# A change to a kernel

A Trainium2 kernel in Tile for eight cores. Each change is traced through the code before it is run; then its result is given, and at the end why.

## The reference

~~~python
import numpy as np
import jax
import jax.numpy as jnp
def _softmax(x, axis=-1):
    return jax.nn.softmax(x, axis=axis)
def _gelu(x):
    return jax.nn.gelu(x, approximate=True)
def _silu(x):
    return jax.nn.silu(x)
def _sigmoid(x):
    return jax.nn.sigmoid(x)
def _layernorm(x, axis=-1, eps=1e-05):
    m = jnp.mean(x, axis=axis, keepdims=True)
    v = jnp.var(x, axis=axis, keepdims=True)
    return (x - m) / jnp.sqrt(v + eps)
def _scatter_add(tgt, idx, src, axis=0):
    return tgt.at[idx].add(src)
def _segment_sum(src, seg, n):
    return jax.ops.segment_sum(src, seg, n)
kernel_name = 'mk_rec_standalone_d1_rec_r8_cd14e1'
def setup_float32(seed: int=0):
    np.random.seed(seed)
    _w = jnp.asarray
    def _rec_inputs():
        import jax
        import jax.numpy as jnp
        _rk = jax.random.key(0)
        r_F = -7.10856e-05 + 0.999911 * jax.random.normal(jax.random.fold_in(_rk, 1), (2048, 64, 128), jnp.float32)
        return r_F
    r_F = _rec_inputs()
    def _L0_rec_setup():
        import jax, jax.numpy as jnp
        import numpy as np
        B, NF, D = (1024, 64, 128)
        key = jax.random.key(0)
        k1, k2, k3, k4 = jax.random.split(key, 4)
        F = jax.random.normal(k1, (B, NF, D), dtype=jnp.float32)
        W = jax.random.normal(k2, (NF, NF, D), dtype=jnp.float32) * 0.05
        K_w = jax.random.normal(k3, (D, D), dtype=jnp.float32) * (1.0 / np.sqrt(D))
        Q_w = jax.random.normal(k4, (D, D), dtype=jnp.float32) * (1.0 / np.sqrt(D))
        return {'F': F, 'W': W, 'K_w': K_w, 'Q_w': Q_w}
    _L0_rec_all = _L0_rec_setup()
    _L0_rec_in = {k: v for k, v in _L0_rec_all.items() if k in ('W', 'K_w', 'Q_w')}
    del _L0_rec_all
    return {'r_F': r_F, 'L0_rec_W': _L0_rec_in['W'], 'L0_rec_K_w': _L0_rec_in['K_w'], 'L0_rec_Q_w': _L0_rec_in['Q_w']}
def reference_float32(r_F, L0_rec_W, L0_rec_K_w, L0_rec_Q_w):
    import jax
    import jax.numpy as jnp
    def _L0_rec_ref(F, W, K_w, Q_w):
        import jax, jax.numpy as jnp
        import numpy as np
        B, NF, D = (1024, 64, 128)
        Kf = jnp.einsum('bjd,ed->bje', F, K_w)
        S = jnp.einsum('bid,bjd->bij', F, Kf)
        out = jnp.einsum('bij,ijd->bid', S, W)
        out = out + jnp.einsum('bid,ed->bie', F, Q_w)
        return out
    y = _L0_rec_ref(r_F, L0_rec_W, L0_rec_K_w, L0_rec_Q_w)
    return y
_drawn_inputs = setup_float32
def setup_float32(seed=0):
    import zlib
    import numpy as np
    out = dict(_drawn_inputs(seed))
    spreads = {}
    factors = {}
    for name, (base, spread) in spreads.items():
        noise = np.random.default_rng([zlib.crc32(name.encode()), seed]).standard_normal(out[name].shape)
        drawn = base * np.exp(spread * noise) if base else spread * noise
        out[name] = jnp.asarray(drawn.astype(out[name].dtype))
    for name, factor in factors.items():
        out[name] = (out[name] * factor).astype(out[name].dtype)
    return out
def setup_inputs():
    return {k: jnp.asarray(v).astype(jnp.bfloat16) for k, v in setup_float32(0).items()}
def reference(**inputs):
    out = reference_float32(**{k: v.astype(jnp.float32) for k, v in inputs.items()})
    return jax.tree.map(lambda v: v.astype(jnp.bfloat16), out)
~~~

## The kernel

This version passes the check below.

~~~python
import contextlib
import numpy as np
from concourse import mybir
import concourse.bass as bass
from concourse.kernels.custom_comms.operand import get_peer_info
from concourse.libnrt import PhysicalAddress
from concourse.replica_groups import logical_to_physical_core_id
from concourse.masks import make_identity
BF = mybir.dt.bfloat16
F32 = mybir.dt.float32
ET = mybir.EngineType
NF, D = 64, 128
ROUNDS = [16] + [32] * 8 + [16]
NE = 3
NR = len(ROUNDS)
EARLY = sum(ROUNDS[:NE])
RU = 6
FBUFS = 2
FIRST = [(0, 0, 0), (0, 0, 1), (0, 2, 0), (0, 0, 4), (0, 1, 1), (0, 1, 4), (0, 2, 1),
         (0, 3, 0), (0, 2, 4), (0, 3, 1), (0, 3, 4), (1, 0, 0), (1, 1, 0),
         (1, 0, 1), (1, 2, 0), (1, 0, 4), (1, 1, 1), (1, 1, 4), (1, 2, 1), (2, 0, 0), (1, 2, 4)]
UNITS = [(r, slice(t, t + 8)) for r, nb in enumerate(ROUNDS) for t in range(0, nb // 2, 8)]
def ranks(r):
    return range(8) if r < NE else range(4, 8) if r == NR - 1 else range(1, 8)
def groups(u):
    return [(1, 4), (4, 8)] if u % RU < 3 and u < 2 * RU else [(max(1, ranks(UNITS[u][0])[0]), 8)]
def pieces(r, ts):
    cuts = [0, 2, 4, 6, 8] if r == 0 else [0, 2, 4, 8] if r == 1 and ts.start == 0 else [0, 4, 8] if r < 3 or (r, ts.start) == (3, 0) else [0, 8]
    return [slice(ts.start + a, ts.start + b) for a, b in zip(cuts, cuts[1:])]
def input_shard_spec():
    return {}
def diag(ap, step, n):
    l = [list(x) for x in ap.ap]
    return bass.AP(ap.tensor, ap.offset, l[:2] + [[step, n]] + l[2:])
def rank_pa(arm, rank):
    logical = arm.logical - arm.logical % 8 + rank
    phys = logical_to_physical_core_id(logical, arm.node_id_4)
    return PhysicalAddress.from_phys(phys, node_id=arm.node_id_4)
def batch0(rank, r):
    if r < NE:
        return 8 * sum(ROUNDS[:r]) + rank * ROUNDS[r]
    if r == NR - 1:
        return 8 * EARLY + (rank - 4) * ROUNDS[r]
    return 8 * EARLY + 4 * ROUNDS[-1] + 7 * sum(ROUNDS[NE:r]) + (rank - 1) * ROUNDS[r]
def rows(x, b0, nb):
    return x[b0:b0 + nb].rearrange("b (h t) d -> (b h) t d", t=nb // 2)
def kernel(tc, ins, outs):
    nc = tc.nc
    F, W, Kw, Qw = ins["r_F"], ins["L0_rec_W"], ins["L0_rec_K_w"], ins["L0_rec_Q_w"]
    out = outs[0]
    with contextlib.ExitStack() as es:
        E = es.enter_context
        const = E(tc.sbuf_pool(name="const", bufs=1))
        opool = E(tc.sbuf_pool(name="opool", bufs=1))
        work = E(tc.sbuf_pool(name="work", bufs=1))
        loads = E(tc.sbuf_pool(name="loads", bufs=1))
        rpool = E(tc.sbuf_pool(name="rpool", bufs=1))
        psum = E(tc.psum_pool(name="psum", bufs=1))
        osb = [opool.tile([128, nb // 2, D], BF, name=f"o{r}") for r, nb in enumerate(ROUNDS)]
        recv = [rpool.tile([128, 7, 8, D], BF, name=f"recv{k}") for k in range(RU)]
        wt = [const.tile([128, 16, D], BF, name=f"wt{k}") for k in range(2)]
        wsh = [const.tile([128, 2, D], BF, name=f"wsh{k}") for k in range(2)]
        ksb = const.tile([128, D], BF, name="ksb")
        qsb = const.tile([128, D], BF, name="qsb")
        qT = const.tile([128, D], BF, name="qT")
        ident = const.tile([128, 128], BF, name="ident")
        warm = const.tile([128, 512], BF, name="warm")
        scr = const.tile([128, 8], BF, name="scr")
        fts = {}
        def f_tile(r):
            T = ROUNDS[r] // 2
            bufs = 1 if T == 8 else FBUFS
            fts[r] = loads.tile([128, T, D], BF, name=f"f{T}", tag=f"f{T}", bufs=bufs)
        n_first = sum(1 for nb in ROUNDS[:NE] if nb == 16)
        for r in range(NE + 1):
            f_tile(r)
        pid = nc.scalar.partition_id()
        lsem = [tc.alloc_semaphore(f"ld{k}") for k in range(2)]
        def load_f(r):
            f_tile(r)
            n = ROUNDS[r]
            with tc.tile_critical(name=f"load{r}", done={(lsem[r % 2], 16): [fts[r]]}):
                nc.scalar.dma_start(
                    out=fts[r][:], in_=rows(F[bass.ds(pid * n + batch0(0, r), n)], 0, n),
                    cond=(pid != 0), cond_hint=True).then_inc(lsem[r % 2], 16)
        E(tc.manual_schedule())
        NU = len(UNITS)
        NC = NU - RU
        NP = sum(len(groups(u)) * len(pieces(*UNITS[u])) for u in range(RU))
        cc = E(tc.collective(replica_groups=[list(range(8))], shared_outs=[x[:] for x in recv] + [x[:] for x in wt],
                             sems=NP + RU + 3, alternate_barrier_sems=True))
        it = iter(cc.sems)
        rs = [[[next(it) for _ in groups(u)] for _ in pieces(*UNITS[u])] for u in range(RU)]
        for u in range(RU, NU):
            rs.append([rs[u - RU][-1][-len(groups(u)):]])
        cs = [next(it) for _ in range(RU)] * 2
        wsem = [next(it) for _ in range(2)]
        done = next(it)
        nc.gpsimd.dma_start(out=ksb[:], in_=Kw[:, :])
        make_identity(nc, ident[:])
        nc.vector.memset(warm[:], 0.0)
        nc.gpsimd.dma_start(out=qsb[:], in_=Qw[:, :])
        nc.scalar.copy(scr[:], warm[:, 0:8])
        st = {nb: [const.tile([128, 32, 128], BF, name=f"st{nb}_{k}") for k in range(nb // 16)] for nb in (16, 32)}
        nc.vector.memset(st[16][0][:], 0.0)
        nc.gpsimd.memset(st[32][0][:], 0.0)
        def after(x, y):
            tc.add_manual_dep(x.ins, y.ins.name, mybir.DependencyInfo(
                mybir.DependencyClass.Sync, mybir.DependencyReason.DATA))
        for arm in tc.SwitchCoreId([ET.SP], n=128):
            me = arm.logical % 8
            f0, f1 = (rows(F, batch0(me, r), ROUNDS[r]) for r in range(2))
            for h in range(2):
                nc.sync.dma_start(out=fts[0][:, h * 4:h * 4 + 4], in_=f0[:, h * 4:h * 4 + 4])
            for k in range(2):
                for h in range(2):
                    i0 = h * 32 + (me // 2) * 8 + k * 4 + (me % 2) * 2
                    last_shard = nc.sync.dma_start(out=wsh[k][h * 64:h * 64 + 64],
                                                   in_=W[i0:i0 + 2].rearrange("i j d -> j i d"))
                nc.sync.dma_start(out=fts[1][:, k * 8:k * 8 + 8], in_=f1[:, k * 8:k * 8 + 8])
        for k in range(2):
            inc = cc.remote_dma_broadcast_einops(wt[k][:].rearrange("p (r u) d -> p r (u d)", r=8),
                                                 wsh[k][:].rearrange("p u d -> p (u d)"),
                                                 remote_sem=wsem[k], repeat="R p f -> S p R f", local_sem=done)
            cc.wait_inc(wsem[k], inc, acquire=[wt[k][:]])
        nc.gpsimd.memset(st[32][1][:], 0.0)
        def evac(e, o, i):
            return nc.vector.tensor_copy(o, i) if e == 0 else nc.scalar.copy(o, i)
        pw = psum.tile([128, 512], F32, name="pw", tag="o1")
        def filler(n):
            for _ in range(n):
                nc.tensor.matmul(pw[:, 0:128], warm[:, 0:128], warm[:, 0:128], start=True, stop=True)
        ctx, left = {}, {}
        def begin(r):
            nb = ROUNDS[r]
            c = dict(nb=nb, T=nb // 2, nih=128 // nb, A=64 // nb, g={})
            c["ft"] = work.tile([128, nb, 64], BF, name="ft", tag="ft", bufs=3)
            c["ftc"] = c["ft"][:].rearrange("d b i -> d (b i)")
            c["ftf"] = c["ft"][:].rearrange("d b (h t) -> d (b h) t", t=c["T"])
            c["S"] = st[nb][r % len(st[nb])]
            ctx[r] = c
        def TR(r, k, tag=None):
            c = ctx[r]
            if r == 0:
                for h in range(2):
                    p = psum.tile([128, 4, 128], BF, name="pft", tag=f"{('ft', 's')[h]}{k}")
                    for t in range(2):
                        nc.tensor.transpose(p[:, t, :], fts[r][:, k * 4 + h * 2 + t, :], ident[:])
                    t0 = k * 4 + h * 2
                    evac(h, c["ftf"][:, :, t0:t0 + 2].rearrange("d p t -> d t p"), p[:, 0:2])
                return
            p = psum.tile([128, 4, 128], BF, name="pft", tag=tag or f"ft{k % 2}")
            for t in range(4):
                nc.tensor.transpose(p[:, t, :], fts[r][:, k * 4 + t, :], ident[:])
            evac(k % 2, c["ftf"][:, :, k * 4:k * 4 + 4].rearrange("d p t -> d t p"), p[:])
        def G(r, ch, tag=None):
            c = ctx[r]
            c["g"][ch] = g = work.tile([128, 512], BF, name="g", tag=f"g{ch % 2}", bufs=2)
            n = 256 if r == 0 else 512
            for h in range(512 // n):
                pg = psum.tile([128, n], F32, name="pg", tag=f"{('g', 'ft')[ch]}{h}" if r == 0 else tag or f"g{ch % 2}")
                b = ch * 512 + h * n
                nc.tensor.matmul(pg[:], ksb[:], c["ftc"][:, b:b + n], start=True, stop=True)
                evac(ch % 2 if r else h, g[:, h * n:(h + 1) * n], pg[:])
        def SS(r, ch, tag=None):
            c = ctx[r]
            A, T, nih, e, g = c["A"], c["T"], c["nih"], ch % 2, c["g"][ch]
            ps = psum.tile([128, 4, 128], F32, name="ps", tag=tag or f"s{e}")
            for q in range(4):
                b = ch * 512 + q * 128
                nc.tensor.matmul(ps[:, q, :], c["ftc"][:, b:b + 128], g[:, q * 128:q * 128 + 128],
                                 start=(q == 0), stop=(q == 3))
            n = T // (2 if r == 0 else 1)
            for t0 in range(0, T, n):
                for bp in range(2):
                    for ihp in range(2):
                        hs = slice(ihp * 64, ihp * 64 + 64)
                        c0 = bp * 64 + ihp * 32
                        src = ps[bp * 64:bp * 64 + 64, :, c0:c0 + 32].rearrange(
                            "p q (a t) -> p q a t", a=A)[:, :, :, t0:t0 + n]
                        b0 = ch * 8 + bp
                        base = c["S"][hs, t0 * A:(t0 + n) * A:A].rearrange("p t (b h) -> p h b t", h=nih)[
                            :, ihp * A, b0:ch * 8 + 8:2]
                        evac(e, diag(base, 128 + 1, A), src)
        def O(r, k, hs=None):
            c = ctx[r]
            A, T, S = c["A"], c["T"], c["S"]
            n = 2 if r == 0 or (r, k) == (1, 0) else 4
            for h in hs or range(4 // n):
                po = psum.tile([128, n, 128], F32, name="po", tag=f"o{(k + h + (n == 2 and r)) % 2}")
                t0 = k * 4 + h * n
                for t in range(n):
                    for a in range(A):
                        x = a * T + t0 + t
                        nc.tensor.matmul(po[:, t, :], S[:, (t0 + t) * A + a, :],
                                         wt[(x >> 2) & 1][:, (x >> 3) * 4 + (x & 3), :],
                                         start=(t == 0 and a == 0), stop=False)
                for t in range(n):
                    nc.tensor.matmul(po[:, t, :], c["ftf"][:, :, t0 + t], qT[:], start=False, stop=(t == n - 1))
                left[r, k, h] = evac(1 if (r, k) == (0, 1) else (k + h) % 2, osb[r][:, t0:t0 + n, :], po[:])
        def C(r):
            return ROUNDS[r] // 8
        def run(items):
            for x in items:
                x[0](*x[1:])
        def load(r):
            if NE < r < NR:
                load_f(r)
        def load_next(r):
            for arm in tc.SwitchCoreId([ET.SP], n=128):
                me = arm.logical % 8
                if me in ranks(r):
                    src = rows(F, batch0(me, r), ROUNDS[r])
                    n = 8 if me else 16
                    for t in range(0, 16, n):
                        ld = nc.sync.dma_start(out=fts[r][:, t:t + n], in_=src[:, t:t + n])
                        after(ld, left[r - 2, t // 8, 0] if me else last_shard)
        def q_transpose():
            pq = psum.tile([128, 128], BF, name="pq", tag="g0")
            nc.tensor.transpose(pq[:], qsb[:], ident[:])
            nc.vector.tensor_copy(qT[:], pq[:])
        run([(filler, 18), (begin, 0), (TR, 0, 0), (TR, 0, 1), (filler, 6),
             (G, 0, 0), (G, 0, 1), (filler, 4), (SS, 0, 0), (SS, 0, 1),
             (q_transpose,), (filler, 2), (begin, 1), (TR, 1, 0), (TR, 1, 1), (O, 0, 0),
             (TR, 1, 2, "g0"), (TR, 1, 3, "g1"), (O, 0, 1, [0]), (load_next, 2),
             (G, 1, 0, "ft0"), (G, 1, 1, "ft1"), (G, 1, 2), (G, 1, 3),
             (SS, 1, 0), (SS, 1, 1), (O, 0, 1, [1]), (SS, 1, 2, "ft0"), (SS, 1, 3, "ft1"),
             (begin, 2), (TR, 2, 0, "g0"), (TR, 2, 1, "g1"), (O, 1, 0), (TR, 2, 2), (TR, 2, 3), (O, 1, 1), (load_next, 3),
             (G, 2, 0), (G, 2, 1), (O, 1, 2), (SS, 2, 0), (SS, 2, 1), (G, 2, 2), (G, 2, 3), (O, 1, 3),
             (SS, 2, 2), (SS, 2, 3), (load, 4), (begin, 3), (TR, 3, 0), (TR, 3, 1), (O, 2, 0), (TR, 3, 2), (TR, 3, 3),
             (O, 2, 1), (G, 3, 0), (G, 3, 1), (begin, 4), (O, 2, 2), (SS, 3, 0), (SS, 3, 1), (G, 3, 2), (G, 3, 3),
             (TR, 4, 0), (TR, 4, 1), (O, 2, 3), (SS, 3, 2), (SS, 3, 3), (TR, 4, 2), (TR, 4, 3), (load, 5)])
        def has(f, r, k):
            if r < NR and k < C(r):
                f(r, k)
        for r in range(3, NR):
            if r + 2 < NR:
                begin(r + 2)
            O(r, 0)
            has(G, r + 1, 0), has(G, r + 1, 1)
            O(r, 1)
            has(O, r, 2)
            has(SS, r + 1, 0), has(SS, r + 1, 1)
            has(O, r, 3)
            has(G, r + 1, 2), has(G, r + 1, 3)
            has(TR, r + 2, 0), has(TR, r + 2, 1)
            has(SS, r + 1, 2), has(SS, r + 1, 3)
            has(TR, r + 2, 2), has(TR, r + 2, 3)
            load(r + 3)
        SP = nc.sync
        def store(r, q0, q1, buf, ts):
            nb, T, n = ROUNDS[r], ROUNDS[r] // 2, q1 - q0
            b0 = batch0(q0, r)
            dst = out[b0:b0 + n * nb].rearrange("(q b) (h t) d -> q (b h) t d", q=n, t=T)
            dst = dst.rearrange("q p t d -> p q t d")[:, :, ts]
            SP.dma_start(out=dst.rearrange("p q t d -> p q (t d)"), in_=buf.rearrange("p q t d -> p q (t d)"))
        for arm in tc.SwitchCoreId([ET.Pool, ET.SP], n=128):
            me = arm.logical % 8
            if me == 0:
                peers = {q: (rank_pa(arm, q), get_peer_info(arm.pa, rank_pa(arm, q)).peer_dma_mask) for q in range(1, 8)}
                inc = [0] + [bin(get_peer_info(pa, arm.pa).peer_dma_mask).count("1") for pa, _ in peers.values()]
                cc.wait_entry_barrier(synchronizes=[x[:] for x in recv])
                def arrive(u):
                    r, ts = UNITS[u]
                    for k, p in enumerate(pieces(r, ts)):
                        for (q0, q1), sem in zip(groups(u), rs[u][k]):
                            cc.wait_inc(sem, sum(inc[q0:q1]), acquire=[
                                recv[u % RU][:, q0 - 1:q1 - 1, p.start - ts.start:p.stop - ts.start]])
                acks = 0
                for u in range(RU):
                    arrive(u)
                todo = {}
                for u, (r, ts) in enumerate(UNITS):
                    for k, p in enumerate(pieces(r, ts)):
                        for q0, q1 in ([(0, 1)] if r < NE else []) + groups(u):
                            todo[u, k, q0] = (q1, p)
                todo[0, 0, 0] = (1, slice(0, todo.pop((0, 1, 0))[1].stop))
                order = FIRST + [x for x in todo if x not in FIRST]
                for n, (u, k, q0) in enumerate(order):
                    r, ts = UNITS[u]
                    buf = recv[u % RU]
                    q1, p = todo[u, k, q0]
                    step = max(1, 8 // (p.stop - p.start))
                    for q in range(q0, q1, step):
                        e = min(q + step, q1)
                        src = buf[:, q - 1:e - 1, p.start - ts.start:p.stop - ts.start] if q else osb[r][:, p].unsqueeze(1)
                        store(r, q, e, src, p)
                    if u in [x[0] for x in order[n + 1:]]:
                        continue
                    if u < NC:
                        for q in ranks(UNITS[u + RU][0]):
                            if q:
                                pa, m = peers[q]
                                cc.remote_sem_update(cs[u], pid=pa.pnc, routing_id=pa.rid,
                                                     dma_engine_mask=m & -m, release=[buf[:]], local_sem=done)
                                acks += 1
                        arrive(u + RU)
                cc.wait_inc(done, acks + 2 * nc.gpsimd.remote_dma_broadcast_local_sem_inc, block_collective=True)
            else:
                dst = rank_pa(arm, 0)
                m = get_peer_info(arm.pa, dst).peer_dma_mask
                for u, (r, ts) in enumerate(UNITS):
                    if me not in ranks(r):
                        continue
                    if u >= RU:
                        cc.wait_inc(cs[u - RU], 1, block_collective=True)
                    for k, p in enumerate(pieces(r, ts)):
                        sem = rs[u][k][[q0 <= me < q1 for q0, q1 in groups(u)].index(True)]
                        cc.remote_dma(recv[u % RU][:, me - 1, p.start - ts.start:p.stop - ts.start], osb[r][:, p],
                                      remote_sem=sem, pid=dst.pnc, routing_id=dst.rid, dma_engine_mask=m)
                cc.wait_inc(done, 2 * nc.gpsimd.remote_dma_broadcast_local_sem_inc, block_collective=True)
~~~

## The check

Each version is built for the chip and then run in the instruction-level simulator with its race detector on. The run must end, and the outputs must be finite and agree with the reference within bounds. A version can fail by a data race, a semaphore race, a deadlock, NaN or inf, wrong values, a read of memory that it has not written, or a refusal by the build. The simulator fills memory that was never written with NaN and refuses most reads of bytes that still belong to an earlier tile. Tile gives a tile its slot at its first write; tiles of one tag take their slots in the order in which the code first writes them, while other ready work may be reordered; a deadlock over slots is found when the kernel is built.

## Change 1, to the kernel above

~~~diff
--- before.py
+++ after.py
@@ -14,7 +14,7 @@
 NE = 3
 NR = len(ROUNDS)
 EARLY = sum(ROUNDS[:NE])
-RU = 6
+RU = 3
 FBUFS = 2
 FIRST = [(0, 0, 0), (0, 0, 1), (0, 2, 0), (0, 0, 4), (0, 1, 1), (0, 1, 4), (0, 2, 1),
          (0, 3, 0), (0, 2, 4), (0, 3, 1), (0, 3, 4), (1, 0, 0), (1, 1, 0),
@@ -23,10 +23,11 @@
 def ranks(r):
     return range(8) if r < NE else range(4, 8) if r == NR - 1 else range(1, 8)
 def groups(u):
-    return [(1, 4), (4, 8)] if u % RU < 3 and u < 2 * RU else [(max(1, ranks(UNITS[u][0])[0]), 8)]
-def pieces(r, ts):
-    cuts = [0, 2, 4, 6, 8] if r == 0 else [0, 2, 4, 8] if r == 1 and ts.start == 0 else [0, 4, 8] if r < 3 or (r, ts.start) == (3, 0) else [0, 8]
-    return [slice(ts.start + a, ts.start + b) for a, b in zip(cuts, cuts[1:])]
+    return [(1, 4), (4, 8)] if u < 9 else [(max(1, ranks(UNITS[u][0])[0]), 8)]
+def pieces(u):
+    t = UNITS[u][1].start
+    cuts = {0: [0, 2, 4, 6, 8], 1: [0, 2, 4, 8]}.get(u, [0, 4, 8] if u < 6 else [0, 8])
+    return [slice(t + a, t + b) for a, b in zip(cuts, cuts[1:])]
 def input_shard_spec():
     return {}
 def diag(ap, step, n):
@@ -86,14 +87,14 @@
         E(tc.manual_schedule())
         NU = len(UNITS)
         NC = NU - RU
-        NP = sum(len(groups(u)) * len(pieces(*UNITS[u])) for u in range(RU))
+        NP = sum(len(groups(u)) * len(pieces(u)) for u in range(RU))
         cc = E(tc.collective(replica_groups=[list(range(8))], shared_outs=[x[:] for x in recv] + [x[:] for x in wt],
                              sems=NP + RU + 3, alternate_barrier_sems=True))
         it = iter(cc.sems)
-        rs = [[[next(it) for _ in groups(u)] for _ in pieces(*UNITS[u])] for u in range(RU)]
+        rs = [[[next(it) for _ in groups(u)] for _ in pieces(u)] for u in range(RU)]
         for u in range(RU, NU):
-            rs.append([rs[u - RU][-1][-len(groups(u)):]])
-        cs = [next(it) for _ in range(RU)] * 2
+            rs.append([p[-len(groups(u)):] for p in rs[u - RU][-len(pieces(u)):]])
+        cs = [next(it) for _ in range(RU)]
         wsem = [next(it) for _ in range(2)]
         done = next(it)
         nc.gpsimd.dma_start(out=ksb[:], in_=Kw[:, :])
@@ -262,7 +263,7 @@
                 cc.wait_entry_barrier(synchronizes=[x[:] for x in recv])
                 def arrive(u):
                     r, ts = UNITS[u]
-                    for k, p in enumerate(pieces(r, ts)):
+                    for k, p in enumerate(pieces(u)):
                         for (q0, q1), sem in zip(groups(u), rs[u][k]):
                             cc.wait_inc(sem, sum(inc[q0:q1]), acquire=[
                                 recv[u % RU][:, q0 - 1:q1 - 1, p.start - ts.start:p.stop - ts.start]])
@@ -271,7 +272,7 @@
                     arrive(u)
                 todo = {}
                 for u, (r, ts) in enumerate(UNITS):
-                    for k, p in enumerate(pieces(r, ts)):
+                    for k, p in enumerate(pieces(u)):
                         for q0, q1 in ([(0, 1)] if r < NE else []) + groups(u):
                             todo[u, k, q0] = (q1, p)
                 todo[0, 0, 0] = (1, slice(0, todo.pop((0, 1, 0))[1].stop))
@@ -291,7 +292,7 @@
                         for q in ranks(UNITS[u + RU][0]):
                             if q:
                                 pa, m = peers[q]
-                                cc.remote_sem_update(cs[u], pid=pa.pnc, routing_id=pa.rid,
+                                cc.remote_sem_update(cs[u % RU], pid=pa.pnc, routing_id=pa.rid,
                                                      dma_engine_mask=m & -m, release=[buf[:]], local_sem=done)
                                 acks += 1
                         arrive(u + RU)
@@ -303,8 +304,8 @@
                     if me not in ranks(r):
                         continue
                     if u >= RU:
-                        cc.wait_inc(cs[u - RU], 1, block_collective=True)
-                    for k, p in enumerate(pieces(r, ts)):
+                        cc.wait_inc(cs[u % RU], 1, block_collective=True)
+                    for k, p in enumerate(pieces(u)):
                         sem = rs[u][k][[q0 <= me < q1 for q0, q1 in groups(u)].index(True)]
                         cc.remote_dma(recv[u % RU][:, me - 1, p.start - ts.start:p.stop - ts.start], osb[r][:, p],
                                       remote_sem=sem, pid=dst.pnc, routing_id=dst.rid, dma_engine_mask=m)
~~~

### Trace

1. The diff, hunk by hunk.
 - `RU = 3`: three `recv` tiles instead of six, and every `u % RU` changes.
 - `groups(u)`: two groups for all u < 9, one group after that.
 - `pieces` now takes u: u0 has four, u1 three, u2 to u5 two, later units one.
 - `NP`, `rs`, `cs`: fewer semaphores; `rs` for u ≥ RU inherits from the tail pieces of u-RU; `cs` has 3 entries.
 - `arrive` and `todo` call `pieces(u)`.
 - The ack is raised on `cs[u % RU]`.
 - The sender waits on `cs[u % RU]` and uses `pieces(u)`.

2. Units. `ROUNDS` gives T = 8, then 16 eight times, then 8. So u0 is r0, u1 and u2 are r1, u3 and u4 r2, u5 and u6 r3, u7 and u8 r4, and so on up to u15 and u16 for r8 and u17 for r9. NU = 18, NC = 15.

3. Do the new cuts agree with the old ones?
 - Old r0: [0,2,4,6,8], which is u0. Old (1, start 0): [0,2,4,8], which is u1. Old r < 3 or (3,0): [0,4,8], which covers u2, u3, u4, u5. From u6 it is [0,8].
 - `{0: ..., 1: ...}.get(u, [0, 4, 8] if u < 6 else [0, 8])` yields the same list. The slices start at `UNITS[u][1].start`, so u2 gives 8:12 and 12:16. All call sites pass u, and no two-argument call remains.

4. Semaphore count.
 - NP = 2·4 + 2·3 + 2·2 = 18, and `sems=NP + RU + 3` = 24.
 - `it` is drawn 18 times for `rs`, 3 for `cs`, 2 for `wsem`, 1 for `done`, which is 24. The iterator never runs dry.

5. Shape of the inherited `rs`, by hand.
 - u3: `rs[0][-2:]`, pieces 2 and 3 of u0, two semaphores each. u4: `rs[1][-2:]`. u5: `rs[2][-2:]`.
 - u6: `rs[3][-1:]`, the semaphores of u0's piece 3. u7 and u8 follow the same way.
 - u9: `groups` is [(1,8)], so `p[-1:]` keeps the former (4,8) semaphore. u12 and u15 keep it. u17 has `ranks(9)` = 4..7, so [(4,8)], one semaphore.
 - Piece counts fall 4, 2, 1 / 3, 2, 1 / 2, 2, 1 and group counts fall 2, 1, so no tail slice is short. The sender index `[q0 <= me < q1 ...].index(True)` always finds a group for a rank in `ranks(r)`: u17 excludes ranks 1 to 3 through `if me not in ranks(r)`.

6. Can increments of u and u+3 on one arrival semaphore be confused? Take `rs[0][3][1]`, used by u0 and u3.
 - Rank 5 raises it for u3 only after `cc.wait_inc(cs[u % RU], 1, block_collective=True)` with u = 3, on cs[0].
 - Rank 0 raises cs[0] in the block reached after the last store of u0, with `release=[buf[:]]`. Those stores read slices acquired by `arrive(0)`, whose waits include this very semaphore.
 - So the u0 wait has been met before any u3 increment can exist.
 - At u9 ranks 1 to 3 join a semaphore that ranks 4 to 7 used for u6. Their u9 sends wait for u6's ack, which follows every u6 store of both groups. The widening adds no early increment.

7. The ack semaphore: can two increments pile up on cs[0]?
 - Acks on cs[0] belong to releases of u = 0, 3, 6, 9, 12, enabling u = 3, 6, 9, 12, 15. Release of u3 needs u3's arrival from every sending rank, and each sent it after taking the release of u0. So each wait of 1 is consumed before the next increment.
 - Who is acked against who waits: release of u sends to `ranks(UNITS[u + RU][0])` without 0; the waiter is `me in ranks(r)` for that same unit. For u = 14 the acks go to ranks 4 to 7, and only these wait for u17. For u = 15, 16, 17, `if u < NC` is false and no one waits.
 - The old `cs` was a list of six repeated twice, equal to an index modulo RU; the new modulo form selects semaphores the same way.

8. Reuse of `recv`, the riskiest memory. Middle trip: u7 goes into recv[1] after u4.
 - Writer: `cc.remote_dma(recv[u % RU][:, me - 1, ...], ...)` behind the cs[1] wait.
 - Readers: SP stores of u4, pieces 8 columns in halves, step 2: q = 1..2, 3 for group (1,4), then 4..5, 6..7 for (4,8).
 - DMA issue order proves nothing between these stores and another core's write; as the Trainium skill's DMA page says, order comes from completion semaphores. Here the ack carries `release=[buf[:]]` over the whole tile, so it must wait for those stores to complete, and the builder supplies that wait from the access list.
 - Is the ack placed after the last store in program order? `if u in [x[0] for x in order[n + 1:]]: continue` delays it to the last entry of u. FIRST holds all eleven u0 keys once (0,1,0) is popped, so u0 is released after (0,3,4); u1 after (1,2,4); u2's remaining five keys come next and end in (2,1,4).
 - Every FIRST key exists in `todo`: u0, u1 and (2,0,0) all still have groups starting at 1 and 4.

9. Could the smaller ring deadlock?
 - Pool of rank 0: arrive 0, 1, 2; ack u0; arrive(3); ack u1; arrive(4); ack u2; arrive(5); and so on.
 - Senders push u0, u1, u2 without a gate, so the first three arrivals depend on no ack. arrive(3) needs only ack u0, which precedes it. Ack u1 stands behind arrive(3), but senders reach u4 only after u3, so arrive(3) never needs ack u1. By induction arrive(u+3) needs only acks up to u.
 - The last: ack u14, then arrive(17), then `done`.
 - SP stores of u1 come after arrive(3) in code but need only acquisitions from arrive(1), already past.
 - Does a blocked sender starve its own compute? `osb` has one tile per round, never reused, and the F loads of later rounds run from SP or `nc.scalar`, not behind the Pool waits. PE, VectorE and ScalarE continue.

10. `done` on rank 0. `acks` counts each update: 7 each for u3 to u16 (98) plus 4, so 102, against 81 before. The wait uses that same variable plus the two broadcasts. It balances. Arrival semaphores also count higher; the Trainium skill does not state a largest semaphore value, and the printed lines show no limit.

11. Stores of units 3, 4, 5 now use two groups. `todo` for u3 holds (3,k,0), (3,k,1), (3,k,4). The store covers `batch0(q0, r)` for n·nb consecutive rows, and ranks in a round are consecutive there, so splitting at 4 leaves the same destinations. With q = 3 and e = 4 the slice is buf[:, 2:3], matching `arrive`'s slice 0:3. Nothing is stored twice or left out.

12. SBUF shrinks by three tiles of 7·8·128·2 = 14336 bytes per partition. No operand kind, engine or PSUM tag changes.

13. Weighing. No fault was met. The riskiest access is a sender's write into recv[u % 3] three units after the last use, closed by `cs[u % RU]` raised with `release=[buf[:]]` and waited on before `remote_dma`. What remains is unseen behaviour of the collective object, for example higher semaphore totals. The forecast is that this version passes, with more waiting but the same data flow.

Verdict before the run: it passes the check (chance of passing: 86 in 100).

### Result

The version passed the check.

## Why change 1 passed

A near version failed with a semaphore race:

~~~text
concourse.bass_interp.WorkerRaceCondition: Worker process crashed during simulation: 4 (exit code 1), 5 (exit code 1), 6 (exit code 1), 7 (exit code 1)
Worker 4 raised bass_rust.SemaphoreRace: core 0 (I-3197) increments semaphore 127:collective_24_88 from 1 to 2 and is ordered neither after Pool (I-18934)'s wait for it >= 1 nor after core 0 (I-3176) (incremented it to 1), which that wait counted: on hardware it may land first and be what that wait saw instead.
(The other workers' errors are in this exception's `raised`, and on stderr.)
~~~

From that version to this one (the hunks that bear on the fault; 4 others are left out):

~~~diff
--- before.py
+++ after.py
@@ -87,12 +88,12 @@
         NU = len(UNITS)
         NC = NU - RU
-        NP = sum(len(groups(u)) * len(pieces(*UNITS[u])) for u in range(RU))
+        NP = sum(len(groups(u)) * len(pieces(u)) for u in range(RU))
         cc = E(tc.collective(replica_groups=[list(range(8))], shared_outs=[x[:] for x in recv] + [x[:] for x in wt],
-                             sems=NP + 4, alternate_barrier_sems=True))
+                             sems=NP + RU + 3, alternate_barrier_sems=True))
         it = iter(cc.sems)
-        rs = [[[next(it) for _ in groups(u)] for _ in pieces(*UNITS[u])] for u in range(RU)]
+        rs = [[[next(it) for _ in groups(u)] for _ in pieces(u)] for u in range(RU)]
         for u in range(RU, NU):
-            rs.append([rs[u - RU][-1][-len(groups(u)):]])
-        credit = next(it)
+            rs.append([p[-len(groups(u)):] for p in rs[u - RU][-len(pieces(u)):]])
+        cs = [next(it) for _ in range(RU)]
         wsem = [next(it) for _ in range(2)]
         done = next(it)
@@ -292,5 +293,5 @@
                             if q:
                                 pa, m = peers[q]
-                                cc.remote_sem_update(credit, pid=pa.pnc, routing_id=pa.rid,
+                                cc.remote_sem_update(cs[u % RU], pid=pa.pnc, routing_id=pa.rid,
                                                      dma_engine_mask=m & -m, release=[buf[:]], local_sem=done)
                                 acks += 1
@@ -304,6 +305,6 @@
                         continue
                     if u >= RU:
-                        cc.wait_inc(credit, 1, block_collective=True)
-                    for k, p in enumerate(pieces(r, ts)):
+                        cc.wait_inc(cs[u % RU], 1, block_collective=True)
+                    for k, p in enumerate(pieces(u)):
                         sem = rs[u][k][[q0 <= me < q1 for q0, q1 in groups(u)].index(True)]
                         cc.remote_dma(recv[u % RU][:, me - 1, p.start - ts.start:p.stop - ts.start], osb[r][:, p],
~~~

The place most easily broken is the acknowledgement semaphore, on which rank 0 frees a `recv` slot for each sender. `cs[u % RU]` in both `remote_sem_update` and `wait_inc` keeps it right. The next increment on the same entry comes from the release of unit u+3. That ack carries `release=[buf[:]]`, so it follows the stores of u+3. Those stores need the sender's data, and the sender ships it only after its Pool wait, held by `block_collective=True`, for the ack of u. Each wait is therefore met before its semaphore rises again, and the smaller ring keeps this.

The near version used one `credit` for all slots. Rank 0 can free a second slot without hearing that a sender has taken the first credit. The message shows this: core 0's I-3197 takes the semaphore from 1 to 2, ordered neither after Pool's I-18934 wait for >= 1 nor after I-3176. Which units the two increments released is not printed; likely they are two neighbouring ones. The rule comes from the message and the detector's settled behaviour: a remote increment that the wait did not count must be ordered after the wait or after the increments that the wait counted. If the later credit lands first, the sender's wait is met by the ack of another slot than the one it stands for; what follows from that is not run.

On a chip. No chip run of this version is shown, and a pass in the simulator leaves that open.

The trace in hindsight. Step 7 decided it, by showing that each ack on one entry needs a send that follows the earlier wait; step 6 does the same for arrivals. Step 9 is false in "Pool of rank 0: arrive 0, 1, 2; ack u0; arrive(3)" and "Ack u1 stands behind arrive(3)": the `wait_inc` in `arrive` only declares a count and holds no engine; the stores that read the acquired slices wait, so the acquisitions from arrive(1) are not "already past" either. Its freedom from deadlock stands: each ack waits through `release=` for the stores of its unit, those stores need arrivals that depend only on acks of earlier units, and the first three units need no ack. The counts 18, 24, 81, 102 and 14336 recount correctly. Step 8 rested on the builder ordering `release=` after the stores, and step 10 on no semaphore limit; the pass settles both for the simulator only.

To carry over. When a ring of receive slots across cores is resized, check for each credit semaphore that its next increment depends on data the waiter sends only after its previous wait, or is ordered after the increments which that wait counted; one semaphore per slot gives that here, a shared one does not.
